# A change to a kernel

A Trainium2 kernel in raw Bass for eight cores. Each change is traced through the code before it is run; then its result is given, and at the end why.

## The inputs

From the reference program:

~~~python
kernel_name = 'mk_prb_d1_jaxref_2048_d1a537'
def setup_inputs(seed: int = 0):
    np.random.seed(seed)
    _w = jnp.asarray
    def _L0_attn_setup():
        import jax, jax.numpy as jnp
        import numpy as np
        HEADS = 16
        DIM_HEAD = 128
        key = jax.random.key(seed)
        k1, k2, k3 = jax.random.split(key, 3)
        B, N, D = (2, 2048, 2048)
        dim_inner = HEADS * DIM_HEAD
        x = jax.random.normal(k1, (B, N, D), dtype=jnp.float32)
        w_qkv = jax.random.normal(k2, (D, 3 * dim_inner), dtype=jnp.float32) * D ** (-0.5)
        w_out = jax.random.normal(k3, (dim_inner, D), dtype=jnp.float32) * dim_inner ** (-0.5)
        return {'x': x, 'w_qkv': w_qkv, 'w_out': w_out}
    _L0_attn_in = _L0_attn_setup()
    def _L0_ffn_setup():
        import jax, jax.numpy as jnp
        import numpy as np
        B, S, D, H = (4, 2048, 2048, 8192)
        def fwht(x):
            orig_shape = x.shape
            n = orig_shape[-1]
            x = x.reshape(-1, n)
            h = 1
            while h < n:
                xb = x.reshape(-1, n // (2 * h), 2, h)
                a = xb[:, :, 0, :]
                b = xb[:, :, 1, :]
                x = jnp.stack([a + b, a - b], axis=2).reshape(-1, n)
                h *= 2
            scale = jnp.asarray(1.0 / np.sqrt(n), dtype=x.dtype)
            return (x * scale).reshape(orig_shape)
        key = jax.random.key(seed)
        kx, k1, k2, k3 = jax.random.split(key, 4)
        x = jax.random.normal(kx, (B, S, D), dtype=jnp.float32)
        W1 = jax.random.normal(k1, (H, D), dtype=jnp.float32) * (1.0 / np.sqrt(D))
        W2 = jax.random.normal(k2, (D, H), dtype=jnp.float32) * (1.0 / np.sqrt(H))
        W3 = jax.random.normal(k3, (H, D), dtype=jnp.float32) * (1.0 / np.sqrt(D))
        return {'x': x, 'W1': W1, 'W2': W2, 'W3': W3}
    _L0_ffn_in = _L0_ffn_setup()
    _d = {
        "L0_attn_x": _L0_attn_in["x"],
        "L0_attn_w_qkv": _L0_attn_in["w_qkv"],
        "L0_attn_w_out": _L0_attn_in["w_out"],
        "L0_ffn_W1": _L0_ffn_in["W1"],
        "L0_ffn_W2": _L0_ffn_in["W2"],
        "L0_ffn_W3": _L0_ffn_in["W3"],
    }
    _x0 = _d["L0_attn_x"]
    _d["L0_attn_x"] = jax.random.normal(jax.random.fold_in(jax.random.key(seed), 1), (4, 4096, 2048), dtype=_x0.dtype)
    del _x0
    return _d
~~~

## The kernel

This version passes the check below. Parts that the changes do not touch are left out, as marked.

~~~python
import numpy as np
import ml_dtypes
import concourse.bass as bass
import concourse.mybir as mybir
from concourse.bass_utils import run_bass_kernel_spmd
from contextlib import ExitStack
F32 = mybir.dt.float32
BF16 = mybir.dt.bfloat16
AF = mybir.ActivationFunctionType
ALU = mybir.AluOpType
AX = mybir.AxisListType
D = 2048
SEQ = 4096
OWN = 2048
NH = 16
DH = 128
FH = 8192
NDC = 16
NU = 64
SCALE_Q = 1.0 / float(np.sqrt(128.0))
NEG = -1.0e30
def _popcount_and(n):
    i = np.arange(n)
    pc = np.zeros((n, n), dtype=np.int64)
    a = i[:, None] & i[None, :]
    while np.any(a):
        pc += a & 1
        a >>= 1
    return pc
def _hadamard(n):
    return np.where(_popcount_and(n) % 2 == 0, 1.0, -1.0).astype(np.float32)
def _h64_i2():
    h64 = _hadamard(64)
    m = np.zeros((128, 128), dtype=np.float32)
    for r2 in range(2):
        m[r2::2, r2::2] = h64
    return m
def _own(j, p):
    return 2 * p + j
def _order(j):
    out = []
    for g in range(8):
        a, b = 2 * g, 2 * g + 1
        out += [_own(1 - j, a), _own(j, a), _own(j, b), _own(1 - j, b)]
    return out
def _own_at(p):
    return 4 * (p // 2) + 1 + p % 2
def _amask(j):
    order = _order(j)
    m = np.zeros((128, 2, 256), dtype=np.float32)
    for i in range(2):
        qpos = 128 * _own(j, i) + np.arange(128)[:, None]
        kpos = np.concatenate([128 * t + np.arange(128) for t in order[2 * i:2 * i + 2]])
        m[:, i, :] = np.where(kpos[None, :] <= qpos, 0.0, NEG)
    return m.astype(ml_dtypes.bfloat16)
class Names:
    pass
def build_program():
    nc = bass.Bass("TRN2", target_bir_lowering=False)
    d = Names()
    def ext(name, shape, dt=F32, kind="ExternalInput"):
        return nc.dram_tensor(name, shape, dt, kind=kind).ap()
    d.xf = ext("xf", [SEQ, D])
    d.wq = ext("wq", [4, 128, NDC, 512])
    d.wk = ext("wk", [4, 128, NDC, 512])
    d.wv = ext("wv", [4, 128, NDC, 512])
    d.wout = ext("wout", [D, D])
    d.w13 = ext("w13", [NU, 128, 2 * D])
    d.w2 = ext("w2", [NU, 128, 4, 512])
    d.amask = ext("amask", [128, 2, 256], BF16)
    d.h128 = ext("h128", [128, 128])
    d.h64 = ext("h64", [128, 128])
    d.identf = ext("identf", [128, 128])
    d.out = ext("out", [OWN, D], F32, "ExternalOutput")
    d.WOB = ext("WOB", [D, D], BF16, "Internal")
    d.KS = ext("KS", [D, SEQ], BF16, "Internal")
    d.VS = ext("VS", [NH, 128, 32, DH], BF16, "Internal")
    d.QS = ext("QS", [4, 128, NH, 512], BF16, "Internal")
    d.XNT = ext("XNT", [4, 128, NDC, 512], BF16, "Internal")
    d.AS = ext("AS", [NH, 128, OWN], BF16, "Internal")
    d.W13S = ext("W13S", [NU, 128, 2 * D], BF16, "Internal")
    d.W2S = ext("W2S", [NU, 128, D], BF16, "Internal")
    with ExitStack() as es:
        d.cIdB = es.enter_context(nc.sbuf_tensor("cIdB", [128, 128], BF16)).ap()
        d.cIdF = es.enter_context(nc.sbuf_tensor("cIdF", [128, 128], F32)).ap()
        d.cH128 = es.enter_context(nc.sbuf_tensor("cH128", [128, 128], BF16)).ap()
        d.cH64 = es.enter_context(nc.sbuf_tensor("cH64", [128, 128], BF16)).ap()
        d.cEps = es.enter_context(nc.sbuf_tensor("cEps", [128, 1], F32)).ap()
        d.cst = nc.alloc_semaphore("cst")
        d.cstf = nc.alloc_semaphore("cstf")
        d.ceps = nc.alloc_semaphore("ceps")
        d.cwo = nc.alloc_semaphore("cwo")
        d.cw13 = nc.alloc_semaphore("cw13")
        d.unit = nc.alloc_semaphore("unit")
        blk = es.enter_context(nc.Block())
        _setup(nc, blk, d)
        p1_end = _projections(nc, blk, d)
        p3_end = _attention(nc, blk, d, p1_end)
        _ffn(nc, blk, d, p3_end)
    return nc
def _setup(nc, blk, d):
    def gpsimd(g):
        g.dma_start(out=d.cIdB[:], in_=d.identf[:]).then_inc(d.cst, 16)
        g.dma_start(out=d.cH128[:], in_=d.h128[:]).then_inc(d.cst, 16)
        g.dma_start(out=d.cH64[:], in_=d.h64[:]).then_inc(d.cst, 16)
    def sync(s):
        s.dma_start(out=d.cIdF[:], in_=d.identf[:]).then_inc(d.cstf, 16)
    def vector(v):
        v.memset(d.cEps[:], 1.0e-5).then_inc(d.ceps, 1)
    blk.gpsimd(gpsimd)
    blk.sync(sync)
    blk.vector(vector)
def _projections(nc, blk, d):
    with ExitStack() as es:
        def sb(name, shape, dt):
            return es.enter_context(nc.sbuf_tensor(name, shape, dt)).ap()
        sWk = sb("sWk", [128, 4, NDC, 512], BF16)
        sWv = sb("sWv", [128, 4, NDC, 512], BF16)
        sXT = sb("sXT", [128, 2, NDC, 512], BF16)
        sX = sb("sX", [128, 2, D], F32)
        sXn = sb("sXn", [128, 2, D], BF16)
        sStat = sb("sStat", [128, 2, 8], F32)
        sKev = sb("sKev", [128, 4, 512], BF16)
        sVst = sb("sVst", [128, 2, 4, 4, DH], BF16)
        sW2ld = sb("sW2ld", [128, 4, 512], BF16)
        sW2ev = sb("sW2ev", [128, 4, 512], BF16)
        pT = [es.enter_context(nc.psum_tensor(f"pT{i}", [128, 1024], BF16)).ap() for i in range(2)]
        pMM = [es.enter_context(nc.psum_tensor(f"pMM{i}", [128, 512], F32)).ap() for i in range(4)]
        pSA = [es.enter_context(nc.psum_tensor(f"pSA{i}", [128, 512], F32)).ap() for i in range(2)]
        S = nc.alloc_semaphore
        wvl = [S(f"p1_wvl{i}") for i in range(4)]
        wkl = [S(f"p1_wkl{i}") for i in range(4)]
        wql = [S(f"p1_wql{i}") for i in range(4)]
        xld = [S("p1_xld0"), S("p1_xld1")]
        xql = [S("p1_xql0"), S("p1_xql1")]
        xnst = S("p1_xnst")
        w2l = S("p1_w2l")
        w2st = S("p1_w2st")
        kst = [S(f"p1_kst{i}") for i in range(4)]
        vst = [S(f"p1_vst{i}") for i in range(2)]
        vLn = S("p1_vLn")
        vXt = S("p1_vXt")
        vV = S("p1_vV")
        aSq = S("p1_aSq")
        aSd = S("p1_aSd")
        aK = S("p1_aK")
        aA2 = S("p1_aA2")
        tT = S("p1_tT")
        tV = S("p1_tV")
        tK = S("p1_tK")
        tA = S("p1_tA")
        LN = 6
        groups = []
        for g in range(8):
            if g < 7:
                for b in range(4):
                    groups += [("v", g, b, i) for i in range(4)]
                    groups += [("k", g, b, i) for i in range(4)]
            else:
                groups += [("k", g, b, i) for b in range(4) for i in range(4)]
                groups += [("v", g, b, i) for b in range(4) for i in range(4)]
        NKV = len(groups)
        groups += [("q", l, b, i) for l in range(4) for b in range(4) for i in range(4)]
        NG = len(groups)
        v_before = [sum(x[0] == "v" for x in groups[:n]) for n in range(NG + 1)]
        k_before = [n - v_before[n] for n in range(NG + 1)]
        def bank_free(e, n):
            if n >= 4:
                if groups[n - 4][0] == "v":
                    e.wait_ge(vV, v_before[n - 4] + 1)
                else:
                    e.wait_ge(aK, k_before[n - 4] + 1)
        tile_after = {32 * g + 8 * b + 7: 4 * (g + 1) + b for g in range(7) for b in range(4)}
        w2_after = {32 + 3 * a: a for a in range(NU)}
        def tensor(e):
            e.wait_ge(d.cst, 48)
            def ln_tile(t):
                b = t % 2
                e.wait_ge(vLn, LN * (t + 1))
                for k in range(2):
                    n = 2 * t + k
                    if n >= 2:
                        e.wait_ge(vXt, n - 1)
                    for q in range(8):
                        dc = 8 * k + q
                        ins = e.transpose(pT[n % 2][:, 128 * q:128 * (q + 1)],
                                          sXn[:, b, 128 * dc:128 * (dc + 1)], d.cIdB[:])
                    ins.then_inc(tT, 1)
            def w2_unit(a):
                e.wait_ge(w2l, 16 * (a + 1))
                for k in range(4):
                    n = 4 * a + k
                    if n >= 2:
                        e.wait_ge(aA2, n - 1)
                    e.matmul(pSA[n % 2][:], d.cH128[:], sW2ld[:, k, :], start=True,
                             stop=True).then_inc(tA, 1)
            for t in range(4):
                ln_tile(t)
            for n, (kind, g, b, i) in enumerate(groups):
                p = pMM[n % 4]
                bank_free(e, n)
                if kind == "v":
                    if g == 0 and i == 0:
                        e.wait_ge(wvl[b], 16)
                    e.wait_ge(vXt, 2 * (4 * g + i + 1))
                    for dc in range(NDC):
                        ins = e.matmul(p[:], sXT[:, g % 2, dc, 128 * i:128 * (i + 1)],
                                       sWv[:, b, dc, :], start=(dc == 0), stop=(dc == NDC - 1))
                    ins.then_inc(tV, 1)
                elif kind == "k":
                    if g == 0 and i == 0:
                        e.wait_ge(wkl[b], 16)
                    e.wait_ge(vXt, 2 * (4 * g + 4))
                    for dc in range(NDC):
                        ins = e.matmul(p[:], sWk[:, b, dc, 128 * i:128 * (i + 1)],
                                       sXT[:, g % 2, dc, :], start=(dc == 0), stop=(dc == NDC - 1))
                    ins.then_inc(tK, 1)
                else:
                    if g == 0 and i == 0:
                        e.wait_ge(wql[b], 16)
                    if b == 0 and i == 0:
                        e.wait_ge(xql[g % 2], 16 * (g // 2 + 1))
                    for dc in range(NDC):
                        ins = e.matmul(p[:], sWk[:, b, dc, 128 * i:128 * (i + 1)],
                                       sXT[:, g % 2, dc, :], start=(dc == 0), stop=(dc == NDC - 1))
                    ins.then_inc(tK, 1)
                if n in tile_after:
                    ln_tile(tile_after[n])
                if n in w2_after:
                    w2_unit(w2_after[n])
        def vector(e):
            e.wait_ge(d.ceps, 1)
            def ln_tile(t):
                b = t % 2
                st = sStat[:, b, :]
                e.wait_ge(xld[b], 16 * (t // 2 + 1))
                if t >= 2:
                    e.wait_ge(aSd, t - 1)
                e.reduce_sum(st[:, 0:1], sX[:, b, :], axis=AX.X).then_inc(vLn, 1)
                e.wait_ge(vLn, LN * t + 1)
                e.tensor_scalar_mul(st[:, 1:2], st[:, 0:1], 1.0 / D).then_inc(vLn, 1)
                e.wait_ge(vLn, LN * t + 2)
                e.tensor_mul(st[:, 4:5], st[:, 1:2], st[:, 1:2]).then_inc(vLn, 1)
                e.wait_ge(aSq, t + 1)
                e.wait_ge(vLn, LN * t + 3)
                e.scalar_tensor_tensor(out=st[:, 3:4], in0=st[:, 2:3], scalar=1.0 / D,
                                       in1=st[:, 4:5], op0=ALU.mult,
                                       op1=ALU.subtract).then_inc(vLn, 1)
                e.wait_ge(aSd, t + 1)
                e.reciprocal(st[:, 6:7], st[:, 5:6]).then_inc(vLn, 1)
                e.wait_ge(vLn, LN * t + 5)
                e.tensor_scalar(out=sXn[:, b, :], in0=sX[:, b, :], scalar1=st[:, 1:2],
                                scalar2=st[:, 6:7], op0=ALU.subtract,
                                op1=ALU.mult).then_inc(vLn, 1)
                g, i = t // 4, t % 4
                if g >= 2 and i == 0:
                    e.wait_ge(tK, 16 * (g - 1))
                    e.wait_ge(tV, 16 * (g - 1))
                    e.wait_ge(xnst, 16 * (g - 1))
                for k in range(2):
                    n = 2 * t + k
                    e.wait_ge(tT, n + 1)
                    e.tensor_copy(out=sXT[:, g % 2, 8 * k:8 * (k + 1), 128 * i:128 * (i + 1)],
                                  in_=pT[n % 2][:].rearrange("p (a b) -> p a b", a=8)
                                  ).then_inc(vXt, 1)
            for t in range(4):
                ln_tile(t)
            for n, (kind, g, b, i) in enumerate(groups[:NKV]):
                if kind == "v":
                    m = v_before[n]
                    slot = (m // 4) % 2
                    e.wait_ge(tV, m + 1)
                    if i == 0 and m >= 8:
                        e.wait_ge(vst[slot], 64 * (m // 8))
                    e.tensor_copy(out=sVst[:, slot, :, i, :],
                                  in_=pMM[n % 4][:].rearrange("p (h r) -> p h r", h=4)
                                  ).then_inc(vV, 1)
                if n in tile_after:
                    ln_tile(tile_after[n])
        def scalar(e):
            e.wait_ge(d.ceps, 1)
            def ln_tile(t):
                b = t % 2
                st = sStat[:, b, :]
                e.wait_ge(xld[b], 16 * (t // 2 + 1))
                if t >= 2:
                    e.wait_ge(tT, 2 * (t - 1))
                    e.wait_ge(vLn, LN * (t - 1))
                e.activation(out=sXn[:, b, :], in_=sX[:, b, :], func=AF.Square,
                             accum_out=st[:, 2:3]).then_inc(aSq, 1)
                e.wait_ge(vLn, LN * t + 4)
                e.activation(out=st[:, 5:6], in_=st[:, 3:4], func=AF.Sqrt,
                             bias=d.cEps[:, 0:1]).then_inc(aSd, 1)
            def w2_unit(a):
                if a > 0:
                    e.wait_ge(w2st, 16 * a)
                for k in range(4):
                    n = 4 * a + k
                    e.wait_ge(tA, n + 1)
                    e.activation(out=sW2ev[:, k, :], in_=pSA[n % 2][:], func=AF.Identity,
                                 scale=SCALE_Q).then_inc(aA2, 1)
            for t in range(4):
                ln_tile(t)
            for n, (kind, g, b, i) in enumerate(groups):
                if kind != "v":
                    m = k_before[n]
                    e.wait_ge(tK, m + 1)
                    if m >= 4:
                        e.wait_ge(kst[m % 4], 16 * (m // 4))
                    e.activation(out=sKev[:, m % 4, :], in_=pMM[n % 4][:], func=AF.Identity,
                                 scale=SCALE_Q if kind == "q" else 1.0).then_inc(aK, 1)
                if n in tile_after:
                    ln_tile(tile_after[n])
                if n in w2_after:
                    w2_unit(w2_after[n])
        def sync(e):
            def x_load(t):
                if t >= 2:
                    e.wait_ge(vLn, LN * (t - 1))
                e.dma_start(out=sX[:, t % 2, :],
                            in_=d.xf[128 * t:128 * (t + 1), :]).then_inc(xld[t % 2], 16)
            def xn_store(g):
                e.wait_ge(vXt, 8 * (g + 1))
                e.dma_start(out=d.XNT[g // 2, :, :, 256 * (g % 2):256 * (g % 2 + 1)],
                            in_=sXT[:, g % 2, :, 128:384]).then_inc(xnst, 16)
            def w2_store(a):
                e.wait_ge(aA2, 4 * (a + 1))
                e.dma_start(out=d.W2S[:, 2 * a:2 * a + 2, :], in_=sW2ev[:]).then_inc(w2st, 16)
            def q_load(l):
                if l == 0:
                    e.wait_ge(xnst, 128)
                    e.wait_ge(tV, 112)
                    e.wait_ge(tK, 112)
                elif l == 1:
                    e.wait_ge(tV, 128)
                    e.wait_ge(tK, 128)
                else:
                    e.wait_ge(tK, 128 + 16 * (l - 1))
                e.dma_start(out=sXT[:, l % 2, :, :],
                            in_=d.XNT[l, :, :, :]).then_inc(xql[l % 2], 16)
            for t in range(4):
                x_load(t)
            for n, (kind, g, b, i) in enumerate(groups):
                if n < NKV and n % 32 == 0:
                    xn_store(g)
                if n < NKV and n % 8 == 0 and g < 7:
                    x_load(4 * (g + 1) + n % 32 // 8)
                if n == NKV - 16:
                    q_load(0)
                if n >= NKV and (n - NKV) % 16 == 0 and g < 3:
                    q_load(g + 1)
                if kind == "v":
                    m = v_before[n]
                    if i == 3:
                        e.wait_ge(vV, m + 1)
                        for hq in range(4):
                            e.dma_start(out=d.VS[4 * b + hq, :, 4 * g:4 * (g + 1), :],
                                        in_=sVst[:, (m // 4) % 2, hq, :, :]
                                        ).then_inc(vst[(m // 4) % 2], 16)
                else:
                    m = k_before[n]
                    c = 4 * b + i
                    e.wait_ge(aK, m + 1)
                    if kind == "k":
                        e.dma_start(out=d.KS[128 * c:128 * (c + 1), 512 * g:512 * (g + 1)],
                                    in_=sKev[:, m % 4, :]).then_inc(kst[m % 4], 16)
                    else:
                        e.dma_start(out=d.QS[g, :, c, :],
                                    in_=sKev[:, m % 4, :]).then_inc(kst[m % 4], 16)
                if n in w2_after:
                    w2_store(w2_after[n])
        def gpsimd(e):
            for b in range(4):
                e.dma_start(out=sWv[:, b, :, :], in_=d.wv[b, :, :, :]).then_inc(wvl[b], 16)
                e.dma_start(out=sWk[:, b, :, :], in_=d.wk[b, :, :, :]).then_inc(wkl[b], 16)
            for a in range(NU):
                if a > 0:
                    e.wait_ge(tA, 4 * a)
                else:
                    e.wait_ge(wkl[3], 16)
                e.dma_start(out=sW2ld[:], in_=d.w2[a, :, :]).then_inc(w2l, 16)
            for b in range(4):
                e.wait_ge(tK, 112 + 4 * (b + 1))
                e.dma_start(out=sWk[:, b, :, :], in_=d.wq[b, :, :, :]).then_inc(wql[b], 16)
            e.wait_ge(wql[3], 16)
            e.dma_start(out=d.WOB[:, :], in_=d.wout[:, :]).then_inc(d.cwo, 16)
            for u in range(16):
                e.wait_ge(tK, 128 + 4 * u)
                e.dma_start(out=d.W13S[u, :, :], in_=d.w13[u, :, :]).then_inc(d.cw13, 16)
        blk.tensor(tensor)
        blk.vector(vector)
        blk.scalar(scalar)
        blk.sync(sync)
        blk.gpsimd(gpsimd)
        def end(e):
            e.wait_ge(tK, 192)
            e.wait_ge(tV, 128)
            e.wait_ge(tA, 256)
            e.wait_ge(vXt, 64)
            e.wait_ge(vV, 128)
            e.wait_ge(aK, 192)
            e.wait_ge(aA2, 256)
            e.wait_ge(xnst, 128)
            e.wait_ge(w2st, 64 * 16)
            for i in range(4):
                e.wait_ge(kst[i], 48 * 16)
            for i in range(2):
                e.wait_ge(vst[i], 16 * 64)
        return end
def _attention(nc, blk, d, p1_end):
    with ExitStack() as es:
        def sb(name, shape, dt):
            return es.enter_context(nc.sbuf_tensor(name, shape, dt)).ap()
        cM = sb("cM", [128, 2, 256], BF16)
        sK = sb("sK", [128, 2, SEQ], BF16)
        sV = sb("sV", [128, 2, 32, DH], BF16)
        sQ = sb("sQ", [128, 2, 4, 512], BF16)
        sP = [sb(f"sP{l}", [128, 4, 1024 * (l + 1)], BF16) for l in range(4)]
        sPT = sb("sPT", [128, 4, 2, 512], BF16)
        sNM = sb("sNM", [128, 4, 4, 4], F32)
        sMn = sb("sMn", [128, 4, 4], F32)
        sDl = sb("sDl", [128, 4, 4, 4], F32)
        sL = sb("sL", [128, 4, 4, 4], F32)
        sF = sb("sF", [128, 4, 4, 4], F32)
        sFL = sb("sFL", [128, 4, 4, 4], F32)
        sLt = sb("sLt", [128, 4, 4], F32)
        sRi = sb("sRi", [128, 4, 4], F32)
        sSc = sb("sSc", [128, 4, 4, 4], F32)
        sA = sb("sA", [128, 2, 512], BF16)
        pS = [es.enter_context(nc.psum_tensor(f"p3pS{i}", [128, 1024], F32)).ap()
              for i in range(2)]
        pTT = [es.enter_context(nc.psum_tensor(f"p3pTT{i}", [128, 2, 512], BF16)).ap()
               for i in range(2)]
        pO = [es.enter_context(nc.psum_tensor(f"p3pO{i}", [128, 512], F32)).ap()
              for i in range(2)]
        S = nc.alloc_semaphore
        mld = S("p3_mld")
        ld = [S("p3_ld0"), S("p3_ld1")]
        ast = [S("p3_ast0"), S("p3_ast1")]
        tQK = S("p3_tQK")
        tTP = S("p3_tTP")
        tPV = S("p3_tPV")
        aE = S("p3_aE")
        aF = S("p3_aF")
        aPT = S("p3_aPT")
        aA = d.unit
        vNM = S("p3_vNM")
        vDl = S("p3_vDl")
        vSt = S("p3_vSt")
        vSc = S("p3_vSc")
        vPT = S("p3_vPT")
        vP = S("p3_vP")
        units = [(h, l) for h in range(NH) for l in range(4)]
        NUN = len(units)
        rows_segs = [[(i, s) for i in range(4) for s in range(l + 1)] for l in range(4)]
        base = [sum(4 * (l + 1) for _, l in units[:u]) for u in range(NUN + 1)]
        NB = base[NUN]
        LAG = 7
        def width(l, i, s):
            return 1024 if s < l else 256 * (i + 1)
        steps = []
        scaling = []
        ready, done = 0, 0
        for u in range(NUN):
            for k in range(4 * (units[u][1] + 1)):
                B = base[u] + k
                steps.append(("b", u, k))
                if k == 0 and u > 0:
                    steps.append(("c", u - 1, 0))
                    scaling += [("x", u - 1, x) for x in range(4 * (units[u - 1][1] + 1))]
                steps += scaling[:2]
                del scaling[:2]
                while ready < NUN and base[ready + 1] + LAG <= B + 1:
                    ready += 1
                if done < base[ready]:
                    v = max(x for x in range(NUN) if base[x] <= done)
                    steps.append(("p", v, done - base[v]))
                    done += 1
# ... lines 479 to 481 left out
        for J in range(done, NB):
            v = max(x for x in range(NUN) if base[x] <= J)
            steps.append(("p", v, J - base[v]))
        def on_a(J):
            return J % 5 in (0, 2, 4)
        to_a = [sum(on_a(x) for x in range(J)) for J in range(NB + 1)]
        def pair_out(e, J):
            if on_a(J):
                e.wait_ge(aPT, to_a[J] + 1)
            else:
                e.wait_ge(vPT, J - to_a[J] + 1)
        def first_row(l, jp):
            return max(0, jp - 4 * l)
        def tensor(e):
            p1_end(e)
            e.wait_ge(mld, 16)
            def batch(u, k):
                h, l = units[u]
                i, s = rows_segs[l][k]
                B = base[u] + k
                p = pS[B % 2]
                w = width(l, i, s)
                if l == 0 and k == 0:
                    e.wait_ge(ld[h % 2], 48 * (h // 2 + 1))
                if B >= 2:
                    e.wait_ge(aE, B - 1)
                for c0 in range(0, w, 512):
                    c1 = min(w, c0 + 512)
                    diag = s == l and c1 == w
                    ins = e.matmul(p[:, c0:c1], sQ[:, h % 2, l, 128 * i:128 * (i + 1)],
                                   sK[:, h % 2, 1024 * s + c0:1024 * s + c1],
                                   start=True, stop=not diag)
                    if diag:
                        ins = e.matmul(p[:, w - 256:w], d.cIdB[:], cM[:, i % 2, :],
                                       start=False, stop=True)
                ins.then_inc(tQK, 1)
            def transposes(u, jp):
                h, l = units[u]
                J = base[u] + jp
                i0 = first_row(l, jp)
                if jp % 4 == 0:
                    e.wait_ge(vP, base[u] + 4 * (jp // 4 + 1))
                if J >= 2:
                    pair_out(e, J - 2)
                for sub in range(2):
                    for i in range(i0, 4):
                        jb = 2 * jp + sub
                        ins = e.transpose(pTT[J % 2][:, sub, 128 * i:128 * (i + 1)],
                                          sP[l][:, i, 128 * jb:128 * (jb + 1)], d.cIdB[:])
                ins.then_inc(tTP, 1)
            def values(u, jp):
                h, l = units[u]
                J = base[u] + jp
                q0 = 128 * first_row(l, jp)
                pair_out(e, J)
                if jp == 0 and u >= 2:
                    e.wait_ge(aA, u - 1)
                for sub in range(2):
                    ins = e.matmul(pO[u % 2][:, q0:512], sV[:, h % 2, 2 * jp + sub, :],
                                   sPT[:, J % 4, sub, q0:512], start=(jp == 0 and sub == 0),
                                   stop=(jp == 4 * l + 3 and sub == 1))
                ins.then_inc(tPV, 1)
            before = None
            for kind, u, k in steps:
                if kind == "b":
                    batch(u, k)
                elif kind == "p":
                    transposes(u, k)
                    if before is not None:
                        values(*before)
                    before = (u, k)
            values(*before)
        def vector(e):
            p1_end(e)
            def batch(u, k):
                h, l = units[u]
                i, s = rows_segs[l][k]
                B = base[u] + k
                e.wait_ge(tQK, B + 1)
                if k == 0 and h > 0:
                    e.wait_ge(aE, base[u - 4 + 1])
                e.reduce_max(sNM[:, l, i, s:s + 1], pS[B % 2][:, 0:width(l, i, s)], axis=AX.X,
                             negate=True).then_inc(vNM, 1)
# ... lines 565 to 598 left out
            def scaled(u, x):
                h, l = units[u]
                s, i = x // 4, x % 4
                cols = slice(1024 * s, 1024 * s + width(l, i, s))
                e.wait_ge(vSc, u + 1)
                e.tensor_scalar_mul(sP[l][:, i, cols], sP[l][:, i, cols],
                                    sSc[:, l, i, s:s + 1]).then_inc(vP, 1)
            def pair(u, jp):
                h, l = units[u]
                J = base[u] + jp
# ... lines 609 to 627 left out
        def scalar(e):
            p1_end(e)
            def batch(u, k):
                h, l = units[u]
                i, s = rows_segs[l][k]
                B = base[u] + k
                w = width(l, i, s)
                e.wait_ge(vNM, B + 1)
                if k == 0 and h > 0:
                    e.wait_ge(tTP, base[u - 3])
                    e.wait_ge(vSc, u - 3)
                e.activation(out=sP[l][:, i, 1024 * s:1024 * s + w], in_=pS[B % 2][:, 0:w],
                             func=AF.Exp, bias=sNM[:, l, i, s:s + 1],
                             accum_out=sL[:, l, i, s:s + 1]).then_inc(aE, 1)
            def join(u):
                h, l = units[u]
                if l == 0:
                    return
                n = u - u // 4 - 1
                e.wait_ge(vDl, 2 * n + 2)
                e.activation(out=sF[:, l, :, 0:l + 1], in_=sDl[:, l, :, 0:l + 1],
                             func=AF.Exp).then_inc(aF, 1)
            def pair(u, jp):
                h, l = units[u]
                J = base[u] + jp
                q0 = 128 * first_row(l, jp)
                if on_a(J):
                    e.wait_ge(tTP, J + 1)
                    if J >= 4:
                        e.wait_ge(tPV, J - 3)
                    e.activation(out=sPT[:, J % 4, :, q0:512], in_=pTT[J % 2][:, :, q0:512],
                                 func=AF.Identity).then_inc(aPT, 1)
            def result(u):
                e.wait_ge(tPV, base[u + 1])
                if u >= 2:
                    e.wait_ge(ast[u % 2], 16 * (u // 2))
                e.activation(out=sA[:, u % 2, :], in_=pO[u % 2][:],
                             func=AF.Identity).then_inc(aA, 1)
            for kind, u, k in steps:
                if kind == "b":
                    batch(u, k)
                elif kind == "m":
                    join(u)
                elif kind == "p":
                    pair(u, k)
                    if u > 0 and k == 1:
                        result(u - 1)
            result(NUN - 1)
        def gpsimd(e):
            for u in range(NUN - 16):
                e.wait_ge(aA, u + 1)
                e.dma_start(out=d.W13S[16 + u, :, :],
                            in_=d.w13[16 + u, :, :]).then_inc(d.cw13, 16)
        def sync(e):
            p1_end(e)
            e.dma_start(out=cM[:], in_=d.amask[:, :, :]).then_inc(mld, 16)
            def loads(h):
                if h >= 2:
                    e.wait_ge(tQK, 40 * (h - 1))
                    e.wait_ge(tPV, 40 * (h - 1))
                e.dma_start(out=sK[:, h % 2, :],
                            in_=d.KS[128 * h:128 * (h + 1), :]).then_inc(ld[h % 2], 16)
                e.dma_start(out=sV[:, h % 2, :, :], in_=d.VS[h, :, :, :]).then_inc(ld[h % 2], 16)
                e.dma_start(out=sQ[:, h % 2, :, :],
                            in_=d.QS.rearrange("l p h q -> h p l q")[h, :, :, :]
                            ).then_inc(ld[h % 2], 16)
            loads(0)
            loads(1)
            for u, (h, l) in enumerate(units):
                e.wait_ge(aA, u + 1)
                e.dma_start(out=d.AS[h, :, 512 * l:512 * (l + 1)],
                            in_=sA[:, u % 2, :]).then_inc(ast[u % 2], 16)
                if l == 3 and h + 2 < NH:
                    loads(h + 2)
        blk.tensor(tensor)
# ... lines 703 to 706 left out
        def end(e):
            e.wait_ge(tQK, NB)
            e.wait_ge(tPV, NB)
            e.wait_ge(vP, NB)
            e.wait_ge(aA, NUN)
            e.wait_ge(ast[0], 16 * NUN // 2)
            e.wait_ge(ast[1], 16 * NUN // 2)
        return end
def _ffn(nc, blk, d, p3_end):
    with ExitStack() as es:
        def sb(name, shape, dt):
            return es.enter_context(nc.sbuf_tensor(name, shape, dt)).ap()
        NW2 = 6
        NXO = 4
# ... lines 721 to 730 left out
        pF = es.enter_context(nc.psum_tensor("p4pF", [128, 8, 512], F32)).ap()
        S = nc.alloc_semaphore
# ... lines 733 to 748 left out
        LEAD = 4
        def tensor(e):
            p3_end(e)
            def stage_b(n):
                b = n % 2
                e.wait_ge(vMu, n + 1)
                if n >= 2:
                    e.wait_ge(aH2, n - 1)
                e.matmul(pF[:, 4 + b, :], d.cH64[:], sHb[:, b, :], start=True,
                         stop=True).then_inc(tB, 1)
            for c in range(4):
                e.wait_ge(xnl, 16 * (c + 1))
                for u in range(NU):
# ... lines 762 to 764 left out
                    if n >= 2:
                        e.wait_ge(aSi, n - 1)
                    if c > 0 and u == 0:
                        e.wait_ge(vO, 8 * c - 3)
                    for dc in range(NDC):
# ... lines 770 to 772 left out
                    if n >= 2:
                        e.wait_ge(vMu, n - 1)
                    if c > 0 and u == 0:
                        e.wait_ge(vO, 8 * c - 1)
                    for dc in range(NDC):
# ... lines 778 to 781 left out
                    if u > 0:
                        stage_b(n - 1)
                def w2_tiles(half, u, tiles):
                    m = (2 * c + half) * NU + u
                    e.wait_ge(w2l[m % NW2], 16 * (m // NW2 + 1))
                    for ts in tiles:
                        for db in range(2):
                            ins = e.matmul(pF[:, 2 * ts + db, :],
                                           sH2[:, u, 128 * ts:128 * (ts + 1)],
                                           sW2t[:, m % NW2, 512 * db:512 * (db + 1)],
                                           start=(u == 0), stop=False)
                    return ins
                for half in range(2):
                    if half == 0:
                        e.wait_ge(aH2, NU * c + NU - 1)
                        if c > 0:
                            e.wait_ge(vO, 8 * c)
                        for u in range(LEAD):
                            w2_tiles(half, u, (3,))
                        stage_b(NU * c + NU - 1)
                        e.wait_ge(aSi, NU * (c + 1))
                        e.wait_ge(vMu, NU * (c + 1))
                        for u in range(LEAD):
                            w2_tiles(half, u, (0, 1))
                        e.wait_ge(aH2, NU * (c + 1))
                        for u in range(LEAD):
                            w2_tiles(half, u, (2,)).then_inc(tG, 1)
                    else:
                        e.wait_ge(vO, 8 * c + 3)
                        for u in range(LEAD):
                            w2_tiles(half, u, (0, 1, 2))
                        e.wait_ge(vO, 8 * c + 4)
                        for u in range(LEAD):
                            w2_tiles(half, u, (3,)).then_inc(tG, 1)
                    for u in range(LEAD, NU):
                        w2_tiles(half, u, range(4)).then_inc(tG, 1)
                    e.wait_ge(atl, 16 * (c + 1))
                    e.wait_ge(wol, 16 * (2 * c + half + 1))
                    for ts in range(4):
                        for cc in range(NH):
# ... lines 822 to 827 left out
        def scalar(e):
            p3_end(e)
            def stage_b(n):
                e.wait_ge(tB, n + 1)
                if n % NU == 0 and n > 0:
                    e.wait_ge(tG, 2 * n)
                e.activation(out=sH2[:, n % NU, :], in_=pF[:, 4 + n % 2, :], func=AF.Copy,
                             scale=0.125).then_inc(aH2, 1)
            for c in range(4):
                for u in range(NU):
                    n = NU * c + u
                    b = u % 2
                    if u > 0:
                        stage_b(n - 1)
                    e.wait_ge(tU, n + 1)
                    if n >= 2:
                        e.wait_ge(vMu, n - 1)
                    e.activation(out=sSil[:, b, :], in_=pF[:, b, :],
                                 func=AF.Silu).then_inc(aSi, 1)
                stage_b(NU * c + NU - 1)
        def vector(e):
            p3_end(e)
            for c in range(4):
                for u in range(NU):
                    n = NU * c + u
                    b = u % 2
                    e.wait_ge(tL, n + 1)
                    e.wait_ge(aSi, n + 1)
                    if n >= 2:
                        e.wait_ge(tB, n - 1)
                    e.tensor_tensor(out=sHb[:, b, :], in0=pF[:, 2 + b, :], in1=sSil[:, b, :],
                                    op=ALU.mult).then_inc(vMu, 1)
                for k in range(8 * c, 8 * c + 8):
                    ts = k % 4
                    e.wait_ge(xol[k % NXO], 16 * (k // NXO + 1))
                    if k >= 2:
                        e.wait_ge(ost[k % 2], 16 * (k // 2))
                    e.wait_ge(tO, k + 1)
                    e.tensor_tensor(out=sOut[:, k % 2, :],
                                    in0=pF[:, 2 * ts:2 * ts + 2, :].rearrange("p a b -> p (a b)"),
                                    in1=sXo[:, k % NXO, :], op=ALU.add).then_inc(vO, 1)
        def sync(e):
# ... lines 870 to 872 left out
            def xn_load(c):
                if c > 0:
                    e.wait_ge(tL, NU * c)
                e.dma_start(out=sXnTc[:, :, :], in_=d.XNT[c, :, :, :]).then_inc(xnl, 16)
            def w13_load(n):
                if n >= 3:
                    e.wait_ge(tL, n - 2)
                e.dma_start(out=sW13t[:, n % 3, :],
                            in_=d.W13S[n % NU, :, :]).then_inc(w13l[n % 3], 16)
            def w2_load(m):
                half, u = m // NU % 2, m % NU
                if m >= NW2:
                    e.wait_ge(tG, m - NW2 + 1)
                e.dma_start(out=sW2t[:, m % NW2, :],
                            in_=d.W2S[u, :, 1024 * half:1024 * (half + 1)]
                            ).then_inc(w2l[m % NW2], 16)
            def at_load(c):
                if c > 0:
                    e.wait_ge(tO, 8 * c)
                e.dma_start(out=sAt[:, :, :],
                            in_=d.AS.rearrange("h p q -> p h q")[:, :, 512 * c:512 * (c + 1)]
                            ).then_inc(atl, 16)
            def wo_load(i):
                if i > 0:
                    e.wait_ge(tO, 4 * i)
                e.dma_start(out=sWo[:, :, :],
                            in_=d.WOB.rearrange("(h p) n -> p h n", p=128)
                            [:, :, 1024 * (i % 2):1024 * (i % 2 + 1)]).then_inc(wol, 16)
            def x_load(k):
                t, half = 4 * (k // 8) + k % 4, k // 4 % 2
                if k >= NXO:
                    e.wait_ge(vO, k - NXO + 1)
                e.dma_start(out=sXo[:, k % NXO, :],
                            in_=d.xf[128 * _own_at(t):128 * (_own_at(t) + 1), 1024 * half:1024 * (half + 1)]
                            ).then_inc(xol[k % NXO], 16)
            def store(k):
                t, half = 4 * (k // 8) + k % 4, k // 4 % 2
                e.wait_ge(vO, k + 1)
                e.dma_start(out=d.out[128 * t:128 * (t + 1), 1024 * half:1024 * (half + 1)],
                            in_=sOut[:, k % 2, :]).then_inc(ost[k % 2], 16)
            xn_load(0)
            for n in range(3):
                w13_load(n)
            for c in range(4):
# ... lines 917 to 924 left out
                for u in range(NU):
                    w2_load(2 * NU * c + u)
                    if u == 8 and c < 3:
                        xn_load(c + 1)
                    if u in (40, 44, 48, 52):
                        x_load(8 * c + (u - 40) // 4)
                for u in range(NW2):
                    w2_load(2 * NU * c + NU + u)
# ... lines 933 to 935 left out
                for u in range(NW2, NU):
                    w2_load(2 * NU * c + NU + u)
                    if u in (40, 44, 48, 52):
                        x_load(8 * c + 4 + (u - 40) // 4)
                    if c < 3 and u >= NU - 3:
                        w13_load(NU * (c + 1) + u - (NU - 3))
            for k in range(28, 32):
# ... lines 943 to 949 left out
def kernel(L0_attn_x, L0_attn_w_qkv, L0_attn_w_out, L0_ffn_W1, L0_ffn_W2,
           L0_ffn_W3):
    x = np.asarray(L0_attn_x, dtype=np.float32)
    wqkv = np.asarray(L0_attn_w_qkv, dtype=np.float32)
    wq, wk, wv = (np.ascontiguousarray(
        wqkv[:, i * D:(i + 1) * D].reshape(NDC, 128, 4, 512).transpose(2, 1, 0, 3))
        for i in range(3))
# ... lines 957 to 969 left out
    for c in range(8):
        b, j = c // 2, c % 2
        xb = np.ascontiguousarray(x[b].reshape(32, 128, D)[_order(j)].reshape(SEQ, D))
        in_maps.append(dict(xf=xb, wq=wq, wk=wk, wv=wv, wout=wout, w13=w13, w2=w2,
                            amask=masks[j], h128=h128c, h64=h64c, identf=identf))
    res = run_bass_kernel_spmd(nc, in_maps, core_ids=list(range(8)))
# ... lines 976 to 983 left out
~~~

## The check

Each version is built for the chip and then run in the instruction-level simulator with its race detector on. The run must end, and the outputs must be finite and agree with the reference within bounds. A version can fail by a data race, a semaphore race, a deadlock, NaN or inf, wrong values, a read of memory that it has not written, or a refusal by the build. The simulator fills memory that was never written with NaN and refuses most reads of bytes that still belong to an earlier tile. The race detector takes semaphore waits and drains, with what follows from them, as order. Queue order serves between TensorE's matmuls and transposes, except in the row-tile case below; on another engine it does not order a compute instruction's write after an earlier compute instruction's read, whatever the distance. It also counts as data races, when nothing orders them, two engines on one PSUM bank and 32-partition quadrant, reads included; two matmuls from different row tiles of one tiling mode into one bank and quadrant; and two Pool instructions in which different Q7 cores both read or both write the same 16 partitions, the cores being counted from each operand's start partition. A wait on an engine's compute instruction covers its earlier compute instructions. Most reads of SBUF or PSUM bytes last written under another tensor's name are refused, padding included.

## Change 1, to the kernel above

~~~diff
--- before.py
+++ after.py
@@ -128,9 +128,9 @@
         pMM = [es.enter_context(nc.psum_tensor(f"pMM{i}", [128, 512], F32)).ap() for i in range(4)]
         pSA = [es.enter_context(nc.psum_tensor(f"pSA{i}", [128, 512], F32)).ap() for i in range(2)]
         S = nc.alloc_semaphore
-        wvl = [S(f"p1_wvl{i}") for i in range(4)]
-        wkl = [S(f"p1_wkl{i}") for i in range(4)]
-        wql = [S(f"p1_wql{i}") for i in range(4)]
+        wvl = [S(f"p1_wvl{i}") for i in range(8)]
+        wkl = [S(f"p1_wkl{i}") for i in range(8)]
+        wql = [S(f"p1_wql{i}") for i in range(8)]
         xld = [S("p1_xld0"), S("p1_xld1")]
         xql = [S("p1_xql0"), S("p1_xql1")]
         xnst = S("p1_xnst")
@@ -151,7 +151,11 @@
         tA = S("p1_tA")
         LN = 6
         groups = []
-        for g in range(8):
+        for b in range(4):
+            for g in range(2):
+                groups += [("v", g, b, i) for i in range(4)]
+                groups += [("k", g, b, i) for i in range(4)]
+        for g in range(2, 8):
             if g < 7:
                 for b in range(4):
                     groups += [("v", g, b, i) for i in range(4)]
@@ -170,11 +174,17 @@
                     e.wait_ge(vV, v_before[n - 4] + 1)
                 else:
                     e.wait_ge(aK, k_before[n - 4] + 1)
-        tile_after = {32 * g + 8 * b + 7: 4 * (g + 1) + b for g in range(7) for b in range(4)}
-        w2_after = {32 + 3 * a: a for a in range(NU)}
+        last = {g: max(n for n in range(NKV) if groups[n][1] == g) for g in range(8)}
+        ln_after = {0: 5, 2: 6, 4: 7, 40: 8, 48: 9, 56: 10, 58: 11}
+        tr_after = {1: 4, 3: 5, 5: 6, 7: 7, 55: 8, 57: 9, 59: 10, 61: 11}
+        for g in range(3, 8):
+            for b in range(4):
+                ln_after[32 * (g - 1) + 8 * b] = 4 * g + b
+                tr_after[32 * (g - 1) + 8 * b + 5] = 4 * g + b
+        w2_after = {64 + 5 * hu // 4: hu for hu in range(2 * NU)}
         def tensor(e):
             e.wait_ge(d.cst, 48)
-            def ln_tile(t):
+            def transposes(t):
                 b = t % 2
                 e.wait_ge(vLn, LN * (t + 1))
                 for k in range(2):
@@ -186,22 +196,24 @@
                         ins = e.transpose(pT[n % 2][:, 128 * q:128 * (q + 1)],
                                           sXn[:, b, 128 * dc:128 * (dc + 1)], d.cIdB[:])
                     ins.then_inc(tT, 1)
-            def w2_unit(a):
+            def w2_half(hu):
+                a = hu // 2
                 e.wait_ge(w2l, 16 * (a + 1))
-                for k in range(4):
+                for k in range(2 * (hu % 2), 2 * (hu % 2) + 2):
                     n = 4 * a + k
                     if n >= 2:
                         e.wait_ge(aA2, n - 1)
                     e.matmul(pSA[n % 2][:], d.cH128[:], sW2ld[:, k, :], start=True,
                              stop=True).then_inc(tA, 1)
             for t in range(4):
-                ln_tile(t)
+                transposes(t)
             for n, (kind, g, b, i) in enumerate(groups):
                 p = pMM[n % 4]
                 bank_free(e, n)
                 if kind == "v":
                     if g == 0 and i == 0:
-                        e.wait_ge(wvl[b], 16)
+                        e.wait_ge(wvl[2 * b], 16)
+                        e.wait_ge(wvl[2 * b + 1], 16)
                     e.wait_ge(vXt, 2 * (4 * g + i + 1))
                     for dc in range(NDC):
                         ins = e.matmul(p[:], sXT[:, g % 2, dc, 128 * i:128 * (i + 1)],
@@ -209,7 +221,8 @@
                     ins.then_inc(tV, 1)
                 elif kind == "k":
                     if g == 0 and i == 0:
-                        e.wait_ge(wkl[b], 16)
+                        e.wait_ge(wkl[2 * b], 16)
+                        e.wait_ge(wkl[2 * b + 1], 16)
                     e.wait_ge(vXt, 2 * (4 * g + 4))
                     for dc in range(NDC):
                         ins = e.matmul(p[:], sWk[:, b, dc, 128 * i:128 * (i + 1)],
@@ -217,17 +230,18 @@
                     ins.then_inc(tK, 1)
                 else:
                     if g == 0 and i == 0:
-                        e.wait_ge(wql[b], 16)
+                        e.wait_ge(wql[2 * b], 16)
+                        e.wait_ge(wql[2 * b + 1], 16)
                     if b == 0 and i == 0:
                         e.wait_ge(xql[g % 2], 16 * (g // 2 + 1))
                     for dc in range(NDC):
                         ins = e.matmul(p[:], sWk[:, b, dc, 128 * i:128 * (i + 1)],
                                        sXT[:, g % 2, dc, :], start=(dc == 0), stop=(dc == NDC - 1))
                     ins.then_inc(tK, 1)
-                if n in tile_after:
-                    ln_tile(tile_after[n])
+                if n in tr_after:
+                    transposes(tr_after[n])
                 if n in w2_after:
-                    w2_unit(w2_after[n])
+                    w2_half(w2_after[n])
         def vector(e):
             e.wait_ge(d.ceps, 1)
             def ln_tile(t):
@@ -252,10 +266,11 @@
                 e.tensor_scalar(out=sXn[:, b, :], in0=sX[:, b, :], scalar1=st[:, 1:2],
                                 scalar2=st[:, 6:7], op0=ALU.subtract,
                                 op1=ALU.mult).then_inc(vLn, 1)
+            def copies(t):
                 g, i = t // 4, t % 4
                 if g >= 2 and i == 0:
-                    e.wait_ge(tK, 16 * (g - 1))
-                    e.wait_ge(tV, 16 * (g - 1))
+                    e.wait_ge(tK, k_before[last[g - 2] + 1])
+                    e.wait_ge(tV, v_before[last[g - 2] + 1])
                     e.wait_ge(xnst, 16 * (g - 1))
                 for k in range(2):
                     n = 2 * t + k
@@ -265,6 +280,8 @@
                                   ).then_inc(vXt, 1)
             for t in range(4):
                 ln_tile(t)
+                copies(t)
+            ln_tile(4)
             for n, (kind, g, b, i) in enumerate(groups[:NKV]):
                 if kind == "v":
                     m = v_before[n]
@@ -275,8 +292,10 @@
                     e.tensor_copy(out=sVst[:, slot, :, i, :],
                                   in_=pMM[n % 4][:].rearrange("p (h r) -> p h r", h=4)
                                   ).then_inc(vV, 1)
-                if n in tile_after:
-                    ln_tile(tile_after[n])
+                if n in ln_after:
+                    ln_tile(ln_after[n])
+                if n in tr_after:
+                    copies(tr_after[n])
         def scalar(e):
             e.wait_ge(d.ceps, 1)
             def ln_tile(t):
@@ -291,15 +310,16 @@
                 e.wait_ge(vLn, LN * t + 4)
                 e.activation(out=st[:, 5:6], in_=st[:, 3:4], func=AF.Sqrt,
                              bias=d.cEps[:, 0:1]).then_inc(aSd, 1)
-            def w2_unit(a):
-                if a > 0:
+            def w2_half(hu):
+                a = hu // 2
+                if a > 0 and hu % 2 == 0:
                     e.wait_ge(w2st, 16 * a)
-                for k in range(4):
+                for k in range(2 * (hu % 2), 2 * (hu % 2) + 2):
                     n = 4 * a + k
                     e.wait_ge(tA, n + 1)
                     e.activation(out=sW2ev[:, k, :], in_=pSA[n % 2][:], func=AF.Identity,
                                  scale=SCALE_Q).then_inc(aA2, 1)
-            for t in range(4):
+            for t in range(5):
                 ln_tile(t)
             for n, (kind, g, b, i) in enumerate(groups):
                 if kind != "v":
@@ -309,10 +329,10 @@
                         e.wait_ge(kst[m % 4], 16 * (m // 4))
                     e.activation(out=sKev[:, m % 4, :], in_=pMM[n % 4][:], func=AF.Identity,
                                  scale=SCALE_Q if kind == "q" else 1.0).then_inc(aK, 1)
-                if n in tile_after:
-                    ln_tile(tile_after[n])
+                if n in ln_after:
+                    ln_tile(ln_after[n])
                 if n in w2_after:
-                    w2_unit(w2_after[n])
+                    w2_half(w2_after[n])
         def sync(e):
             def x_load(t):
                 if t >= 2:
@@ -338,13 +358,13 @@
                     e.wait_ge(tK, 128 + 16 * (l - 1))
                 e.dma_start(out=sXT[:, l % 2, :, :],
                             in_=d.XNT[l, :, :, :]).then_inc(xql[l % 2], 16)
-            for t in range(4):
+            for t in range(7):
                 x_load(t)
             for n, (kind, g, b, i) in enumerate(groups):
-                if n < NKV and n % 32 == 0:
+                if n in (0, 8) or n in range(64, NKV, 32):
                     xn_store(g)
-                if n < NKV and n % 8 == 0 and g < 7:
-                    x_load(4 * (g + 1) + n % 32 // 8)
+                if n >= 2 and n - 2 in ln_after and ln_after[n - 2] + 2 < 32:
+                    x_load(ln_after[n - 2] + 2)
                 if n == NKV - 16:
                     q_load(0)
                 if n >= NKV and (n - NKV) % 16 == 0 and g < 3:
@@ -367,22 +387,33 @@
                     else:
                         e.dma_start(out=d.QS[g, :, c, :],
                                     in_=sKev[:, m % 4, :]).then_inc(kst[m % 4], 16)
-                if n in w2_after:
-                    w2_store(w2_after[n])
+                if n in w2_after and w2_after[n] % 2 == 1:
+                    w2_store(w2_after[n] // 2)
         def gpsimd(e):
             for b in range(4):
-                e.dma_start(out=sWv[:, b, :, :], in_=d.wv[b, :, :, :]).then_inc(wvl[b], 16)
-                e.dma_start(out=sWk[:, b, :, :], in_=d.wk[b, :, :, :]).then_inc(wkl[b], 16)
+                for half in range(2):
+                    if b > 0:
+                        e.wait_ge(wkl[2 * b - 2 + half], 16)
+                    e.dma_start(out=sWv[:, b, 8 * half:8 * half + 8, :],
+                                in_=d.wv[b, :, 8 * half:8 * half + 8, :]).then_inc(wvl[2 * b + half], 16)
+                for half in range(2):
+                    e.wait_ge(wvl[2 * b + half], 16)
+                    e.dma_start(out=sWk[:, b, 8 * half:8 * half + 8, :],
+                                in_=d.wk[b, :, 8 * half:8 * half + 8, :]).then_inc(wkl[2 * b + half], 16)
             for a in range(NU):
                 if a > 0:
                     e.wait_ge(tA, 4 * a)
                 else:
-                    e.wait_ge(wkl[3], 16)
+                    e.wait_ge(wkl[7], 16)
                 e.dma_start(out=sW2ld[:], in_=d.w2[a, :, :]).then_inc(w2l, 16)
             for b in range(4):
                 e.wait_ge(tK, 112 + 4 * (b + 1))
-                e.dma_start(out=sWk[:, b, :, :], in_=d.wq[b, :, :, :]).then_inc(wql[b], 16)
-            e.wait_ge(wql[3], 16)
+                for half in range(2):
+                    if b > 0:
+                        e.wait_ge(wql[2 * b - 2 + half], 16)
+                    e.dma_start(out=sWk[:, b, 8 * half:8 * half + 8, :],
+                                in_=d.wq[b, :, 8 * half:8 * half + 8, :]).then_inc(wql[2 * b + half], 16)
+            e.wait_ge(wql[7], 16)
             e.dma_start(out=d.WOB[:, :], in_=d.wout[:, :]).then_inc(d.cwo, 16)
             for u in range(16):
                 e.wait_ge(tK, 128 + 4 * u)
~~~

### Trace

1. The hunks, in order.
   - Semaphores: `wvl`, `wkl`, `wql` grow from 4 to 8 each.
   - `groups`: blocks of g=0 and g=1 interleave by b; g=2..7 keep their old order.
   - `tile_after` becomes `ln_after` and `tr_after`, `last` is new, and `w2_after` now counts half units from n=64.
   - Tensor: `transposes` and `w2_half`, and two weight waits per b.
   - Vector: `ln_tile` and `copies` are split, with new tK/tV thresholds for sXT.
   - Scalar: five prologue tiles, and `w2_half`.
   - Sync: seven prologue loads, moved `xn_store`/`x_load`, and W2 stores on odd halves.
   - GpSimd: sWv/sWk loads in two halves, chained by waits.

2. Group order. n = 16b + 8g + (v 0..3, k 4..7) for g<2 gives 64 groups; g=2..6 fill n=64..223, g=7 has k at 224..239 and v at 240..255. NKV stays 256, and tK before n=224 is still 112, so `tK, 112 + 4 * (b + 1)` still means that the last k use of sWk[b] is over. `q_load(0)` at n=240 waits tV 112 and tK 112, which cover g=6, the last user of slot 0.

3. Does every group see its sXT tiles? g=0 uses tiles 0..3, copied in the prologue. `tr_after` puts tiles 4..7 at n=1,3,5,7. At n=8 the need is vXt 10, at n=12 it is 16; the copies reach 16 at n=7. Tiles 8..11 come at n=55,57,59,61, before n=64. Tiles 12..15 come at 69,77,85,93, before n=96. Tiles 28..31 come at 197..221, before 224. All producers stand ahead of consumers on the tensor queue.

4. Is sXT slot 0 overwritten early? `copies(8)` at n=55 waits `tK, k_before[last[g - 2] + 1]`. last[0]=16·3+7=55, so the thresholds are tK 28 and tV 28. The 28 k groups up to 55 include all 16 of g=0 (and 12 of g=1), in tensor order. Tensor issues group 55 before `transposes(8)`, so the wait can be met. For g=3, last[1]=63 gives 32 and 32; copies come at n=69. For g=7, last[5]=191 gives 96, the old 16·6. The thresholds hold.

5. The XNT stores read sXT too. `xn_store` runs at n=0 (g=0), 8 (g=1, vXt 16 reached at vector n=7), 64, 96, ..., 224 (g=2..7): eight stores, xnst 128. `copies(8)` waits xnst 16. Could store 1 supply part of that 16? The Trainium skill's DMA page warns that two DMAs sharing a semaphore can fill each other's count. In the old text as well store 1 needed only vXt 16, and no wait on `xnst` stood before it. The relation has not changed: store 1 is still before the wait in program time, and store 2 still needs vXt 24, which lies after the wait for 16. The exposure is neither new nor wider in order terms; some residual doubt stays with it, since the version that passes carried the same pair through the same detector.

6. Layer norm start. Scalar does tiles 0..4 and vector runs `ln_tile(4)` after `copies(3)`. Scalar's Square of tile 4 writes sXn slot 0 after `tT, 2 * (t - 1)` = 6 (tile 2's transposes) and vLn 18. Tensor does four transposes in its prologue, so 6 arrives. Vector's own write to sXn for tile 4 waits aSq 5, which follows tT 6; splitting off `copies` removes no needed order.

7. Tiles 5..7. Vector at n=0, 2, 4; scalar at the same n. Tile 6 needs tT 10, made by tensor after n=1; tile 7 needs tT 12, made after n=3. Tensor at n=1 needs vLn 30 (prologue) and for pT vXt 7 and 8. At n=5 it needs vLn 42, which vector gives at n=2. At n=7 it needs vLn 48, given at n=4, where scalar first waits tK 1 from tensor n=4. Nothing points forward.

8. X loads. The prologue issues 0..6; load 6 waits vLn 30, which vector reaches without any later sync instruction. Then n=2 issues 7 (vLn 36), n=4 issues 8 (vLn 42), n=6 issues 9 (vLn 48), n=42 issues 10, n=50 issues 11, n=58 and 60 issue 12 and 13, and n=202 issues 31. Each load waits for the end of tile t-2, which includes its Square through aSq, and keeps one load in flight per xld.
   Could sync stall at n=60 on vLn 72? Tile 11 is at vector and scalar n=58, needing tT 20 from tensor n=57, which needs vLn 60 (tile 9, n=48) and vXt 17 and 18 from n=55. The chain only goes back.

9. Stat columns. st[:,0:1] and st[:,1:2] of tile t are rewritten after vector's waits on vLn from tile t-2 (`LN * t + 5`) and `LN * t + 1`. st[:,5:6] is rewritten by scalar after vLn covers the reciprocal. These waits stayed inside `ln_tile`.

10. W2 halves. Keys 64+5·hu//4 give 64, 65, 66, 67, 69, ..., 222, all distinct, below NKV. Even halves do k=0,1, odd ones k=2,3, so n=4a+k runs in order and tA ends at 256. GpSimd overwrites sW2ld only after `tA, 4 * a`, both halves. Scalar rewrites sW2ev after w2st 16a at the even half; the odd half touches other columns and follows on that wait. The store at odd hu waits aA2 4(a+1). Scalar at n=66 waits for the store sync issues at n=65; sync there needs xn_store(2) (vXt 24, reached at n=61) and vV, none later than n=65. pSA banks are reused after `aA2, n - 1`.

11. Weights. Each half has its own semaphore, raised once; tensor waits for both at g=0,i=0. wv[b] half waits wkl of b-1, and wk half waits wvl of the same b, no cycle. `w2` waits wkl[7]; tA 252 comes by n=220, before tK 116 is needed. Twelve more semaphores bring projections to 48. The cast loads stay on GpSimd, as the Trainium skill's DMA page requires for a cast.

12. K and V staging. `bank_free` goes by kind of n-4, vst by v count (slot m//4 mod 2), kst by k count; the destinations use g and b. With blocks always v then k of four, scalar at n=60 needs stores from n=52..55, which sync issues without n=60.

13. Left-out lines in attention and the FFN use none of the altered names as far as printed. The riskiest access is `copies(8)` into sXT slot 0 at n=55; it is closed by the tK 28 and tV 28 waits plus xnst 16. The forecast is a pass, with the shared xnst as the small doubt.

Verdict before the run: it passes the check (chance of passing: 92 in 100).

### Result

The version passed the check. It also gave the right result on a Trainium2 chip.

## Why change 1 passed

A near version failed with a semaphore race:

~~~text
SemaphoreRace: Pool (I-9996) waits for semaphore $106 p1_wvl0 >= 16, which can be met by Pool (I-9994) (incremented it to 16) and also by Pool (I-9995) (incremented it to 32): on hardware the wait may pass after either.
~~~

From that version to this one (the hunks that bear on the fault; 3 others are left out):

~~~diff
--- before.py
+++ after.py
@@ -129,7 +129,7 @@
         pSA = [es.enter_context(nc.psum_tensor(f"pSA{i}", [128, 512], F32)).ap() for i in range(2)]
         S = nc.alloc_semaphore
-        wvl = [S(f"p1_wvl{i}") for i in range(4)]
-        wkl = [S(f"p1_wkl{i}") for i in range(4)]
-        wql = [S(f"p1_wql{i}") for i in range(4)]
+        wvl = [S(f"p1_wvl{i}") for i in range(8)]
+        wkl = [S(f"p1_wkl{i}") for i in range(8)]
+        wql = [S(f"p1_wql{i}") for i in range(8)]
         xld = [S("p1_xld0"), S("p1_xld1")]
         xql = [S("p1_xql0"), S("p1_xql1")]
@@ -391,16 +394,16 @@
                 for half in range(2):
                     if b > 0:
-                        e.wait_ge(wkl[b - 1], 16 * (half + 1))
+                        e.wait_ge(wkl[2 * b - 2 + half], 16)
                     e.dma_start(out=sWv[:, b, 8 * half:8 * half + 8, :],
-                                in_=d.wv[b, :, 8 * half:8 * half + 8, :]).then_inc(wvl[b], 16)
+                                in_=d.wv[b, :, 8 * half:8 * half + 8, :]).then_inc(wvl[2 * b + half], 16)
                 for half in range(2):
-                    e.wait_ge(wvl[b], 16 * (half + 1))
+                    e.wait_ge(wvl[2 * b + half], 16)
                     e.dma_start(out=sWk[:, b, 8 * half:8 * half + 8, :],
-                                in_=d.wk[b, :, 8 * half:8 * half + 8, :]).then_inc(wkl[b], 16)
+                                in_=d.wk[b, :, 8 * half:8 * half + 8, :]).then_inc(wkl[2 * b + half], 16)
             for a in range(NU):
                 if a > 0:
                     e.wait_ge(tA, 4 * a)
                 else:
-                    e.wait_ge(wkl[3], 32)
+                    e.wait_ge(wkl[7], 16)
                 e.dma_start(out=sW2ld[:], in_=d.w2[a, :, :]).then_inc(w2l, 16)
             for b in range(4):
@@ -408,8 +411,8 @@
                 for half in range(2):
                     if b > 0:
-                        e.wait_ge(wql[b - 1], 16 * (half + 1))
+                        e.wait_ge(wql[2 * b - 2 + half], 16)
                     e.dma_start(out=sWk[:, b, 8 * half:8 * half + 8, :],
-                                in_=d.wq[b, :, 8 * half:8 * half + 8, :]).then_inc(wql[b], 16)
-            e.wait_ge(wql[3], 32)
+                                in_=d.wq[b, :, 8 * half:8 * half + 8, :]).then_inc(wql[2 * b + half], 16)
+            e.wait_ge(wql[7], 16)
             e.dma_start(out=d.WOB[:, :], in_=d.wout[:, :]).then_inc(d.cwo, 16)
             for u in range(16):
~~~

The easiest place to break was pacing the halved weight loads on GpSimd. In the near version, for b=0, both sWv halves were issued with no wait between them, and both added 16 to `wvl[0]`. The next line, `e.wait_ge(wvl[b], 16 * (half + 1))` with half=0, could be met by either DMA. The message shows this: I-9996 waits for p1_wvl0 >= 16, and I-9994 (to 16) and I-9995 (to 32) can both meet it.

The passing lines raise `wvl[2 * b + half]` once each and wait on that index, so only one DMA can supply each 16. `wkl` and `wql` follow the same pattern. The message gives the rule that a wait must not be satisfiable by different increments that nothing orders. The Trainium skill's DMA page agrees: two DMAs in flight on one semaphore can fill each other's count, so each in-flight slot needs its own semaphore.

The near version's tensor waits on these semaphores are not printed. If they asked for the full 32, they covered both halves, and the early wait disturbed only pacing, not data. No chip run of the near version is shown.

The trace in hindsight. Step 11 decided it: "Each half has its own semaphore, raised once". A clause is false: step 12 says "With blocks always v then k of four", but g=7 has sixteen k groups and then sixteen v groups, as step 2 states, and only q groups follow. The slip is harmless, because `bank_free`, `vst` and `kst` go by the counts of each kind. Recounts agree: tK 28 at `last[0]` = 55, last W2 key 222, last x load at n=202, 48 projection semaphores.

Step 13 ranked `copies(8)` as riskiest, whereas the near run failed on the weight semaphores. Step 5 left the shared `xnst` open and leaned partly on the old version having passed. The result shows that the detector does not report it; why it does not is not shown. The correct chip run does not prove that the two stores complete in order.

Step 13 touches left-out lines only "as far as printed".

To carry over. When one load is split into halves that share a semaphore, check whether a wait for the first 16 can be met by the second half; give each half its own semaphore, issue the second half only after a wait for the first, or wait only for the full total.
